# A change to a kernel

A Trainium2 kernel in raw Bass. Each change is traced through the code before it is run; then its result is given, and at the end why.

## The inputs

From the reference program:

~~~python
kernel_name = 'mk_gnn_preln_d2_gnn_r32_a035f3'
~~~

The reference program's inputs, by name, type and shape:

~~~text
x: float32 [50000, 128]
src: int32 [50000]
dst: int32 [50000]
edge_attr_50: float32 [50000, 50]
edge_weight: float32 [50000]
L1_gnn_We1: float32 [50, 128]
L1_gnn_be1: float32 [128]
L1_gnn_We2: float32 [128, 128]
L1_gnn_be2: float32 [128]
L1_gnn_Wn1: float32 [128, 128]
L1_gnn_bn1: float32 [128]
L1_gnn_Wn2: float32 [128, 128]
L1_gnn_bn2: float32 [128]
~~~

## The kernel

This version passes the check below. Parts that the changes do not touch are left out, as marked.

~~~python
import concourse.bass as bass
from concourse import mybir
from contextlib import ExitStack
ALU = mybir.AluOpType
ACT = mybir.ActivationFunctionType
F32 = mybir.dt.float32
F16 = mybir.dt.float16
BF16 = mybir.dt.bfloat16
I32 = mybir.dt.int32
N = 50000
D = 128
DE = 50
P = 128
Q = 32
T = N // P
TAIL = N - P * T
K = 10
NG = T // K
PAIRS = K // 2
RING = 8
ACT_K = 2
ACT_TILES = 8
AHEAD = {1: 4, 2: 6}
ZW = 132
EPS = 1e-5
MAGIC = float(0x5F3759DF)
NEWTON = 3
RSQRT_STEPS = 1 + 4 * NEWTON
assert NG * K == T and NG % 3 == 0 and NG % 2 == 1 and PAIRS > 2
assert ACT_TILES == K - 2 and RING % 2 == 0 and NG % 2 == 1 and 2 < NG % RING < RING and max(AHEAD.values()) <= RING - 2
class Steps:
    def __init__(self, sem, waited=None):
        self.eng, self.sem, self.start, self.n, self.waited = None, sem, 0, 0, waited
    def link(self, instruction, scalar=False):
        instruction.then_inc(self.sem, 1)
        self.n += 1
        self.eng.wait_ge(self.sem, self.start + self.n)
        if self.waited and scalar:
            self.eng.sem_inc(self.waited, 1)
    def enter(self, i, per_turn, first=0):
        self.before = self.start + self.n - first * per_turn
        self.start, self.n, self.per_turn = i * per_turn + self.before, 0, per_turn
    def leave(self, turns):
        assert self.n == self.per_turn, (self.n, self.per_turn)
        self.start, self.n = self.before + turns * self.per_turn, 0
def build(nc, x, src, dst, src_by_tile, dst_by_tile, attr_t, edge_weight, we1, be1, we2, be2, wn1, bn1, wn2, bn2, out):
    main = P * T
    with ExitStack() as ctx:
        def sb(name, shape, dt=F32):
            return ctx.enter_context(nc.sbuf_tensor(name, shape, dt))
        def sem(name):
            return ctx.enter_context(nc.semaphore(name))
        g_table = nc.dram_tensor("g_table", (N, D), F32).ap()
        z_table = nc.dram_tensor("z_table", (N + P, ZW), F32).ap()
        m_table = nc.dram_tensor("m_table", (N + P, D), F32).ap()
        def rows(table):
            return table[0:main, :].rearrange("(p t) d -> p t d", t=T)
        src_i, dst_i = sb("src_i", [P, T + 1], I32), sb("dst_i", [P, T + 1], I32)
# ... lines 59 to 63 left out
        before = sb("before", [P, 3 * P])
        spare_row = sb("spare_row", [P, 1])
        zeros = sb("zeros", [P, K * D])
        w1e, w2e, w1n, w2n = sb("w1e", [DE, D]), sb("w2e", [D, D]), sb("w1n", [D, D]), sb("w2n", [D, D])
        b1e, b1n = sb("b1e", [D, 1]), sb("b1n", [D, 1])
# ... lines 69 to 99 left out
        def layernorm_coefficients(e, steps, n, k, eps_d, dis, st, small, scale, shift):
            layernorm_scale(e, steps, n, k, eps_d, st, small, scale)
            return layernorm_shift(e, steps, n, k, dis, small, scale, shift)
        ln_steps = 5 + RSQRT_STEPS
        def pairs(tiles):
            return [range(j, min(j + 2, tiles)) for j in range(0, tiles, 2)]
        def size(g):
            if isinstance(g, int) and g >= NG:
                return (1, TAIL) if g == NG else (0, 0)
            return K, P
# ... lines 110 to 119 left out
        class LayernormNodes:
            def __init__(self, stack, name, table, eps_d, dis, ahead):
                def buf(name_, shape):
                    return stack.enter_context(nc.sbuf_tensor(name_ + name, shape, F32))
                def flag(name_):
                    return stack.enter_context(nc.semaphore(name_ + name))
# ... lines 126 to 131 left out
            def load(self, sp, g, i, b, tiles, n):
                sp.dma_start(self.rows[0:n, b, 0:tiles, :], node_rows(self.table, g, tiles)).then_inc(self.rows_in[b], 16)
            def stats(self, dve, g, i, b, js, n):
                dve.wait_ge(self.rows_in[b], i * 16 + 16)
                for j in js:
                    last = nc.vector.bn_stats(self.st[0:n, b * K + j, :], self.rows[0:n, b, j, 0:D])
                return last
            def norm(self, to, b, js, n):
                for j in js:
                    at = b * K + j
                    last = nc.scalar.activation(to[0:n, b, j, :], self.rows[0:n, b, j, 0:D], ACT.Relu,
                                                scale=self.coef[0:n, 0, at:at + 1], bias=self.coef[0:n, 1, at:at + 1])
                return last
# ... lines 145 to 176 left out
        def node_group_ahead(g, i, b, m):
            to = g + m, i + (b + m) // RING, (b + m) % RING, *size(g + m)
            return to if to[3] else None
# ... lines 180 to 186 left out
        with ExitStack() as ph:
            hot_q = ph.enter_context(nc.sbuf_tensor("hot_q", [P, 3, P, K], BF16))
            hot_r = ph.enter_context(nc.sbuf_tensor("hot_r", [P, 3, K, T + 1], BF16))
            iota_q = ph.enter_context(nc.sbuf_tensor("iota_q", [P, P, K], F16))
            q_short = ph.enter_context(nc.sbuf_tensor("q_short", [P, T + 1], F16))
            iota_r = ph.enter_context(nc.sbuf_tensor("iota_r", [P, T + 1], F16))
            q = ph.enter_context(nc.sbuf_tensor("q", [P, T + 1], F32))
            r = ph.enter_context(nc.sbuf_tensor("r", [P, T + 1], F32))
            t1 = ph.enter_context(nc.sbuf_tensor("t1", [P, T + 1], F32))
            i1 = ph.enter_context(nc.sbuf_tensor("i1", [P, T + 1], I32))
            rest, term = (ph.enter_context(nc.sbuf_tensor(n, [3 * Q, D], F32)) for n in ("rest", "term"))
            r_now = ph.enter_context(nc.sbuf_tensor("r_now1", [P, 3, K], F32))
            deg = ph.enter_context(nc.psum_tensor("deg", [P, 512], F32))
            edges_in, weights_in = ph.enter_context(nc.semaphore("edges_in")), sem("weights_in")
            pads_set, consts_set = ph.enter_context(nc.semaphore("pads_set")), sem("consts_set")
            rows_set = ph.enter_context(nc.semaphore("rows_set"))
            squares = ph.enter_context(nc.sbuf_tensor("squares", [P, ACT_K, T + 1], BF16))
            q_ready, r_ready = (ph.enter_context(nc.semaphore(n)) for n in ("q_ready", "r_ready"))
            squares_ready = ph.enter_context(nc.semaphore("squares_ready"))
            act_hots_ready = ph.enter_context(nc.semaphore("act_hots_ready"))
            hots_ready = ph.enter_context(nc.semaphore("hots_ready"))
            hots_used = ph.enter_context(nc.semaphore("hots_used"))
            block = ph.enter_context(nc.Block())
            PADS, CONSTS = 3, 9
            @block.sync
            def _(sp):
                sp.wait_ge(pads_set, PADS)
                for held, edges in ((src_i, src), (dst_i, dst), (ew, edge_weight)):
                    sp.dma_start(held[:, 0:T], edges[0:main].rearrange("(p t) -> p t", t=T)).then_inc(edges_in, 16)
                    sp.dma_start(held[0:TAIL, T:T + 1], edges[main:N].rearrange("(p t) -> p t", t=1)).then_inc(edges_in, 16)
                for held, w in ((w1e, we1), (w2e, we2), (w1n, wn1), (w2n, wn2)):
                    sp.dma_start(held[:, :], w[:, :]).then_inc(weights_in, 16)
                for held, b in ((b1e, be1), (b1n, bn1)):
                    sp.dma_start(held[:, :], b.rearrange("(p t) -> p t", t=1)).then_inc(weights_in, 16)
                for held, b in ((b2e, be2), (b2n, bn2)):
                    sp.dma_start(held[:, :], b.partition_broadcast(3 * Q)).then_inc(weights_in, 16)
                for b in range(RING):
                    nodes_1.load(sp, b, 0, b, K, P)
                sp.wait_ge(weights_in, 16 * 8)
                sp.wait_ge(consts_set, CONSTS)
                for b, (table, at, n) in enumerate(((z_table, N, P // 2), (z_table, N + P // 2, P // 2),
                                                    (m_table, main, TAIL // 2), (m_table, main + TAIL // 2, TAIL // 2))):
                    sp.dma_start(table[at:at + n, :], zeros[0:n, 0:table.shape[1]]).then_inc(stored[b], 16)
                for b in range(4, RING):
                    sp.dma_start(m_table[N + b:N + b + 1, :], zeros[0:1, 0:D]).then_inc(stored[b], 16)
            @block.gpsimd
            def _(pool):
                for held in (src_i, dst_i, ew):
                    nc.gpsimd.memset(held[:, T:T + 1], 0).then_inc(pads_set, 1)
                nc.gpsimd.iota(iota_q[:, :, :], [[1, P], [0, K]], base=0, channel_multiplier=0,
                               allow_small_or_imprecise_dtypes=True).then_inc(consts_set, 1)
                nc.gpsimd.iota(iota_r[:, :], [[1, T + 1]], base=0, channel_multiplier=0,
                               allow_small_or_imprecise_dtypes=True).then_inc(consts_set, 1)
                nc.gpsimd.iota(spare_row[:, :], [[0, 1]], base=N, channel_multiplier=1,
                               allow_small_or_imprecise_dtypes=True).then_inc(consts_set, 1)
                nc.gpsimd.memset(zeros[:, :], 0.0).then_inc(consts_set, 1)
                nc.gpsimd.memset(before[:, :], 1.0).then_inc(consts_set, 1)
                nc.gpsimd.memset(ident[:, :], 0.0).then_inc(consts_set, 1)
                pool.wait_ge(consts_set, 6)
                nc.gpsimd.affine_select(out=ident[:, :], in_=ident[:, :], compare_op=ALU.not_equal, fill=1.0, base=0,
                                        pattern=[[-1, P]], channel_multiplier=1).then_inc(consts_set, 1)
                for at in (0, 2 * P):
                    nc.gpsimd.affine_select(out=before[:, at:at + P], in_=before[:, at:at + P], compare_op=ALU.is_gt,
                                            fill=0.0, base=0, pattern=[[-1, P]],
                                            channel_multiplier=1).then_inc(consts_set, 1)
                pool_steps.eng = pool
                pool.wait_ge(weights_in, 16 * 8)
                for b2, terms in ((b2e, b2e_terms), (b2n, b2n_terms)):
                    pool_steps.link(nc.gpsimd.tensor_copy(rest[:, :], b2[:, :]))
                    for quadrant in range(3):
                        pool_steps.link(nc.gpsimd.tensor_copy(terms[:, 0:D], rest[:, :]))
                        for at in range(quadrant + 1, 3):
                            later = slice(at * Q, (at + 1) * Q)
                            pool_steps.link(nc.gpsimd.tensor_copy(term[later, :], terms[later, 0:D]))
                            pool_steps.link(nc.gpsimd.tensor_tensor(rest[later, :], rest[later, :], term[later, :],
                                                                    ALU.subtract))
                    pool_steps.link(nc.gpsimd.tensor_copy(terms[:, D:2 * D], terms[:, 0:D]))
                for b in range(0, AHEAD[1], 2):
                    nodes_1.coefficients(nc.gpsimd, pool_steps, b, b, b // 2, 2, K, P, "scale")
            @block.vector
            def _(dve):
                steps.eng = dve
                steps.link(nc.vector.memset(first_rows[:, :], 0.0))
                for at in range(0, 3 * Q, Q):
                    nc.vector.memset(first_rows[at:at + 1, :], 1.0).then_inc(rows_set, 1)
                dve.wait_ge(edges_in, 16 * 6)
                nc.vector.tensor_copy(src_f[:, :], src_i[:, :])
# ... lines 274 to 293 left out
                with dve.Fori(0, NG // 3) as i:
                    for b in range(3):
                        g = i * 3 + b
                        dve.wait_ge(hots_used, g + 1)
                        nc.vector.tensor_copy(r_now[:, b, :], r[:, bass.ds(g * K, K)]).then_inc(r_ready, 1)
                        nc.vector.tensor_tensor(
                            hot_q[:, b, :, :], iota_q[:, :, :],
# ... lines 301 to 322 left out
            @block.tensor
            def _(pe):
                pe.wait_ge(consts_set, CONSTS)
                pe.wait_ge(rows_set, 3)
                nc.tensor.matmul(deg[:, 0:T + 1], first_rows[:, :],
                                 zeros[0:3 * Q, 0:T + 1].bitcast(BF16)[:, 0:T + 1],
                                 start=True, stop=False, skip_group_check=True)
                pe.sem_inc(hots_used, 3)
                def count(g, b, tiles, n, last_of_all=False):
                    pe.wait_ge(hots_ready, g + 1)
                    for j in range(tiles):
                        if j == K - ACT_K:
                            pe.wait_ge(act_hots_ready, g + 1)
                        last = nc.tensor.matmul(deg[:, 0:T + 1], hot_q[0:n, b, :, j], hot_r[0:n, b, j, :],
                                                start=False, stop=last_of_all, skip_group_check=True)
                    last.then_inc(hots_used, 1)
                with pe.Fori(0, NG // 3) as i:
                    for b in range(3):
                        count(i * 3 + b, b, K, P)
                count(NG, 0, 1, TAIL, last_of_all=True)
            @block.scalar
            def _(act):
                act.wait_ge(consts_set, CONSTS)
                with act.Fori(0, NG // 3) as i:
                    for b in range(3):
                        g = i * 3 + b
                        act.wait_ge(r_ready, g + 1)
                        for m in range(ACT_K):
                            at = K - ACT_K + m
                            last = nc.scalar.activation(squares[:, m, :], iota_r[:, :], ACT.Square,
                                                        scale=-1.0, bias=r_now[:, b, at:at + 1])
                        last.then_inc(squares_ready, 1)
                        act.wait_ge(squares_ready, g + 1)
                        nc.scalar.activation(hot_r[:, b, K - ACT_K:K, :], squares[:, :, :], ACT.Relu,
                                             scale=-1.0, bias=1.0).then_inc(act_hots_ready, 1)
                        act.wait_ge(act_hots_ready, g + 1)
        with ExitStack() as ph:
            def buf(name, shape, dt=F32):
                return ph.enter_context(nc.sbuf_tensor(name, shape, dt))
            def flag(name):
                return ph.enter_context(nc.semaphore(name))
# ... lines 364 to 370 left out
            def _(sp):
                def group(g, i, b, tiles, n):
                    sp.wait_ge(z_ready, g + 1)
                    if to := node_group_ahead(g, i, b, RING):
                        nodes_1.load(sp, *to)
                    sp.dma_start(node_rows(g_table, g, tiles), gt[0:n, b, 0:tiles, :]).then_inc(stored[b], 16)
                    sp.dma_start(node_rows(z_table[0:N, :], g, tiles), zt[0:n, b, 0:tiles, :]).then_inc(stored[b], 16)
                with sp.Fori(0, NG // RING - 1) as i:
                    for b in range(RING):
                        group(i * RING + b, i, b, K, P)
                for g in range((NG // RING - 1) * RING, NG + 1):
                    group(g, g // RING, g % RING, *size(g))
                for b in range(RING):
                    sp.wait_ge(stored[b], 16 + 32 * len(range(b, NG + 1, RING)))
            @block.vector
            def _(dve):
                steps.eng = dve
                for b in range(RING):
                    nc.vector.memset(zt[:, b, :, D + 1:ZW], 0.0).then_inc(fill_set, 1)
                def group(g, i, b, tiles, n):
                    if to := node_group_ahead(g, i, b, AHEAD[1]):
                        nodes_1.stats(dve, *to[:3], range(to[3]), to[4]).then_inc(nodes_1.stats_ready, 1)
                    dve.wait_ge(stored[b], i * 32 + 16)
                    nc.vector.tensor_copy(zt[0:n, b, 0:tiles, D], d_all[0:n, bass.ds(g * K, tiles)])
                    steps.link(nc.vector.tensor_copy(s_now[0:n, b, 0:tiles], s_all[0:n, bass.ds(g * K, tiles)]))
                    dve.wait_ge(g_ready, g + 1)
                    for j in range(tiles):
                        last = nc.vector.scalar_tensor_tensor(
                            out=zt[0:n, b, j, 0:D], in0=xt[0:n, b, j, :], scalar=s_now[0:n, b, j:j + 1],
                            in1=gt[0:n, b, j, :], op0=ALU.mult, op1=ALU.add)
                    last.then_inc(z_ready, 1)
                node_groups(dve, group, steps, 1)
            @block.gpsimd
            def _(pool):
                nodes_1.pool_program(pool, "shift")
            @block.scalar
            def _(act):
                def group(g, i, b, tiles, n):
                    act.wait_ge(nodes_1.coef_ready, g + 1)
                    act.wait_ge(stored[b], i * 32 + 16)
                    nodes_1.norm(gt, b, range(tiles), n).then_inc(g_ready, 1)
                node_groups(act, group)
        def edge_layer(layer):
            mlp = layer == 2
            table, width, gather_i = (z_table, ZW, src_i) if mlp else (g_table, D, dst_i)
            key_f, keys_by_tile = (dst_f, dst_by_tile) if mlp else (src_f, src_by_tile)
            sums_table, sum_width = (m_table, D) if mlp else (z_table, ZW)
            with ExitStack() as ph:
                def buf(name, shape, dt=F32):
                    return ph.enter_context(nc.sbuf_tensor(f"{name}_{layer}", shape, dt))
                def bank(name):
                    return ph.enter_context(nc.psum_tensor(f"{name}_{layer}", [P, 2 * P], F32))
                def flag(name):
                    return ph.enter_context(nc.semaphore(f"{name}_{layer}"))
                got = buf("got", [P, 2, K, width])
                sums = buf("sums", [P, 2, K, sum_width])
                spread = buf("spread", [P, 2, K * P], I32)
                same = buf("same", [P, 2, PAIRS, 3 * P])
                dup = buf("dup", [P, K])
# ... lines 430 to 434 left out
                indices_staged = flag("indices_staged")
                spread_in = [flag(f"spread_in{b}") for b in range(2)]
                look = 2 if mlp else 1
                gathered = [[flag(f"gathered{b}_{k}") for k in range(1 if mlp else PAIRS)] for b in range(2)]
                compared = flag("compared")
                rows_picked = flag("rows_picked")
                summed = flag("summed")
                sums_ready = flag("sums_ready")
                sums_added = flag("sums_added")
                added = flag("added")
                waited = flag("waited")
                if mlp:
                    ea = buf("ea", [DE, 2, K * P])
                    hidden = buf("hidden", [P, 2, 2 * P])
                    normed = buf("normed", [P, 2, K, D])
# ... lines 450 to 453 left out
                    filter_p = [bank(f"filter_p{b}") for b in range(2)]
                    ea_in = [flag(f"ea_in{b}") for b in range(2)]
                    hid_summed = flag("hid_summed")
                    hid_ready = flag("hid_ready")
                    filter_ready, message_ready = flag("filter_ready"), flag("message_ready")
                    coef_ready, normed_ready = flag("coef_ready"), flag("normed_ready")
                else:
                    cleared, fill_set = flag("cleared"), flag("fill_set")
                block = ph.enter_context(nc.Block())
                def pairs(tiles):
                    return [range(j, min(j + 2, tiles)) for j in range(0, tiles, 2)]
                def groups(eng, group, per_turn=None):
                    with eng.Fori(0, NG // 2 - 1) as i:
                        if per_turn is not None:
                            steps.enter(i, per_turn)
                        for b in range(2):
                            group(i * 2 + b, i, b, K, P)
                    if per_turn is not None:
                        steps.leave(NG // 2 - 1)
                    for g in range(NG - 3, NG + 1):
                        group(g, g // 2, g % 2, *size(g))
                def size(g):
                    if isinstance(g, int) and g >= NG:
                        return (1, TAIL) if g == NG else (0, 0)
                    return K, P
                def pair_ahead(g, i, b, k, m):
                    g, i, b, k = (g + 1, i + b, 1 - b, k + m - PAIRS) if k + m >= PAIRS else (g, i, b, k + m)
                    tiles, n = size(g)
                    return (g * PAIRS + k, g, i, b, k, pairs(tiles)[k], n) if k < len(pairs(tiles)) else None
                @block.sync
                def _(sp):
                    def group(g, i, b, tiles, n):
                        at = bass.ds(g * (K * P), tiles * n)
                        sp.wait_ge(compared, g * PAIRS + 1)
                        sp.dma_start(spread[:, b, 0:tiles * n],
                                     keys_by_tile[at].partition_broadcast(P)).then_inc(spread_in[b], 16)
                        if mlp:
                            sp.wait_ge(hid_summed, g * PAIRS + 1)
                            sp.dma_start(ea[:, b, 0:tiles * n], attr_t[:, at]).then_inc(ea_in[b], 16)
                        elif tiles == K:
                            sp.dma_start(rows(m_table)[:, bass.ds(g * K, K), :],
                                         zeros[:, :].rearrange("p (k d) -> p k d", d=D)).then_inc(cleared, 16)
                    groups(sp, group)
                    if mlp:
                        for b in range(RING):
                            nodes_2.load(sp, b, 0, b, K, P)
                    else:
                        sp.wait_ge(cleared, 16 * NG)
                @block.gpsimd
                def _(pool):
                    pool.sem_inc(added, K - 1)
                    at = N + (P // 2 if mlp else 0)
                    pool.dma_start(m_table[at:at + P // 2, :], zeros[0:P // 2, 0:D]).then_inc(sums_added, 16)
                    def gather(b, j, n):
                        got_in = gathered[b][0 if mlp else j // 2]
                        pool.indirect_dma_start(got[0:n, b, j, :], None, table[:, :],
                                                bass.IndirectOffsetOnAxis(gather_at[0:n, b, j:j + 1], axis=0)
                                                ).then_inc(got_in, 16)
                    def group(g, i, b, tiles, n):
                        ahead, ahead_n = size(g + look)
                        to = b if mlp else 1 - b
                        for k, pair in enumerate(pairs(tiles)):
                            if k == 0 and ahead:
                                pool.wait_ge(indices_staged, g + (look + 1))
                                if mlp:
                                    pool.wait_ge(normed_ready, g + 1)
                                else:
                                    pool.wait_ge(summed, g * PAIRS + (PAIRS + 1))
                                pool.sem_inc(waited, 1)
                            for j in pair:
                                if j < ahead:
                                    gather(to, j, ahead_n)
                            pool.wait_ge(sums_added, (g * PAIRS + k) * 32 + 16)
                            pool.sem_inc(added, 1)
                            if k == 0:
                                pool.wait_ge(rows_picked, g + 1)
                            pool.wait_ge(sums_ready, g * PAIRS + (k + 3))
                            pool.sem_inc(waited, 1)
                            for j in pair:
                                pool.indirect_dma_start(
                                    sums_table[:, :], bass.IndirectOffsetOnAxis(sums_at[0:n, b, j:j + 1], axis=0),
                                    sums[0:n, b, j, :], None, compute_op=ALU.add).then_inc(sums_added, 16)
                    for g in range(look):
                        pool.wait_ge(indices_staged, g + 1)
                        for j in range(K):
                            gather(g, j, P)
                    groups(pool, group)
                    pool.wait_ge(sums_added, 16 * (T + 2))
                @block.vector
                def _(dve):
                    steps.eng = dve
                    dve.sem_inc(compared, PAIRS + 1)
                    if mlp:
                        dve.sem_inc(message_ready, 2)
                    def stage_indices(g, b, tiles, n):
                        nc.vector.tensor_copy(gather_at[0:n, b, 0:tiles],
                                              gather_i[0:n, bass.ds(g * K, tiles)]).then_inc(indices_staged, 1)
                    def stage_keys(g, i, b, tiles, n):
                        cols = bass.ds(g * K, tiles)
                        if not mlp:
                            nc.vector.tensor_copy(weight[0:n, b, 0:tiles], ew[0:n, cols])
                        steps.link(nc.vector.tensor_copy(key[0:n, b, 0:tiles], key_f[0:n, cols]))
                        dve.wait_ge(spread_in[b], i * 16 + 16)
                        dve.wait_ge(summed, g * PAIRS + 1)
                    def compare(g, b, k, tiles, n):
                        dve.wait_ge(compared, g * PAIRS + (k + PAIRS))
                        for m, j in enumerate(pairs(tiles)[k]):
                            others = n if tiles == 1 else (m + 1) * P
                            at = m * P
                            mine, theirs = key[0:n, b, j:j + 1], spread[0:n, b, 2 * k * P:2 * k * P + others]
                            if mlp:
                                nc.vector.tensor_scalar(same[0:n, b, k, at:at + others], theirs, mine, None,
                                                        ALU.is_equal)
                            else:
                                nc.vector.tensor_scalar(same[0:n, b, k, at:at + others], theirs, mine,
                                                        weight[0:n, b, j:j + 1], ALU.is_equal, ALU.mult)
                            last = nc.vector.scalar_tensor_tensor(
                                out=junk[0:n, (b + k) % 2, at:at + others], in0=theirs, scalar=mine,
                                in1=before[0:n, at:at + others], op0=ALU.is_equal, op1=ALU.mult,
                                accum_out=dup[0:n, j:j + 1])
                        last.then_inc(compared, 1)
                    def pick_rows(g, b, tiles, n):
                        dve.wait_ge(compared, g * PAIRS + (len(pairs(tiles)) + PAIRS + 1))
                        mine, many, way = key[0:n, b, 0:tiles], dup[0:n, 0:tiles], detour[0:n, 0:tiles]
                        steps.link(nc.vector.tensor_scalar(way, mine, -1.0, spare_row[0:n, :], ALU.mult, ALU.add))
                        steps.link(nc.vector.scalar_tensor_tensor(out=way, in0=many, scalar=1.0, in1=way,
                                                                  op0=ALU.min, op1=ALU.mult))
                        dve.wait_ge(added, g * PAIRS + PAIRS)
                        nc.vector.tensor_tensor(sums_at[0:n, b, 0:tiles], mine, way, ALU.add).then_inc(rows_picked, 1)
                    def norm(g, i, b, tiles, n):
                        dve.wait_ge(gathered[b][0], i * 16 * K + 16 * tiles)
                        nc.vector.tensor_scalar(eps_d[0:n, 0:tiles], got[0:n, b, 0:tiles, D], EPS, None, ALU.mult)
                        for j in range(tiles):
                            last = nc.vector.bn_stats(st[0:n, j, :], got[0:n, b, j, 0:D])
                        steps.link(last)
                        layernorm_coefficients(nc.vector, steps, n, tiles, eps_d[0:n, 0:tiles], None, st, small,
                                               coef[:, b, 0, :], coef[:, b, 1, :]).then_inc(coef_ready, 1)
                    def send(g, b, k, pair, n):
                        p = g * PAIRS + k
                        if k == 0:
                            dve.wait_ge(normed_ready, g + 1)
                        dve.wait_ge(filter_ready, p + 3)
                        dve.wait_ge(summed, p + PAIRS)
                        nc.vector.tensor_tensor(
                            message[0:n, (b + k) % 2, 0:len(pair), :], normed[0:n, b, pair[0]:pair[-1] + 1, :],
                            filter_p[(b + k) % 2][0:n, 0:len(pair) * D].rearrange("p (j d) -> p j d", d=D),
                            ALU.mult).then_inc(message_ready, 1)
                    def group(g, i, b, tiles, n):
                        nxt, nxt_n = size(g + 1)
                        if size(g + 2)[0]:
                            if not mlp:
                                for got_in in gathered[b]:
                                    dve.wait_ge(got_in, i * 32 + 32)
                            stage_indices(g + 2, b, *size(g + 2))
                        if nxt:
                            dve.wait_ge(rows_picked, g + 1)
                            stage_keys(g + 1, i + b, 1 - b, nxt, nxt_n)
                        for k in range(PAIRS):
                            if mlp and k < len(pairs(tiles)):
                                send(g, b, k, pairs(tiles)[k], n)
                            if k < len(pairs(nxt)):
                                compare(g + 1, 1 - b, k, nxt, nxt_n)
                            if mlp and nxt and k == 2:
                                norm(g + 1, i + b, 1 - b, nxt, nxt_n)
                        if nxt:
                            pick_rows(g + 1, 1 - b, nxt, nxt_n)
# ... lines 620 to 624 left out
                    pick_rows(0, 0, K, P)
                    if mlp:
                        norm(0, 0, 0, K, P)
                    groups(dve, group, 2 * (3 + (1 + ln_steps if mlp else 0)))
                    if mlp:
                        for b in range(AHEAD[2]):
                            nodes_2.stats(dve, b, 0, b, range(K), P).then_inc(nodes_2.stats_ready, 1)
# ... lines 632 to 634 left out
                def _(act):
                    act.sem_inc(sums_ready, 2)
                    if mlp:
                        act.sem_inc(hid_ready, 2)
                    else:
                        for b in range(2):
                            nc.scalar.activation(sums[:, b, :, D:ZW], zeros[:, 0:K * (ZW - D)].rearrange(
                                "p (k d) -> p k d", k=K), ACT.Copy).then_inc(fill_set, 1)
                        act.wait_ge(fill_set, 2)
                    def norm(g, b, tiles, n):
                        act.wait_ge(coef_ready, g + 1)
                        for j in range(tiles):
                            last = nc.scalar.activation(
                                normed[0:n, b, j, :], got[0:n, b, j, 0:D], ACT.Relu,
                                scale=coef[0:n, b, 0, j:j + 1], bias=coef[0:n, b, 1, j:j + 1])
                        last.then_inc(normed_ready, 1)
                    def hide(p, g, i, b, k, pair, n):
                        act.wait_ge(hid_summed, p + (PAIRS + 2))
                        act.wait_ge(filter_ready, p + 1)
                        nc.scalar.activation(hidden[:, (b + k) % 2, 0:len(pair) * n],
                                             hidden_p[(b + k) % 2][:, 0:len(pair) * n], ACT.Silu,
                                             bias=b1e[:, 0:1]).then_inc(hid_ready, 1)
                    def group(g, i, b, tiles, n):
                        for k, pair in enumerate(pairs(tiles)):
                            p = g * PAIRS + k
                            if mlp and (to := pair_ahead(g, i, b, k, 2)):
                                hide(*to)
                            act.wait_ge(summed, p + (PAIRS + 2))
                            act.wait_ge(added, p + 1)
                            nc.scalar.activation(
                                sums[0:n, b, pair[0]:pair[-1] + 1, 0:D],
                                pair_sums[(b + k) % 2][0:n, 0:len(pair) * D].rearrange("p (j d) -> p j d", d=D),
                                ACT.Copy).then_inc(sums_ready, 1)
                            if mlp and k == 3 and size(g + 1)[0]:
                                norm(g + 1, 1 - b, *size(g + 1))
                    if mlp:
                        hide(*pair_ahead(0, 0, 0, 0, 0))
                        hide(*pair_ahead(0, 0, 0, 0, 1))
                        norm(0, 0, K, P)
                    groups(act, group)
                    if mlp:
                        act.wait_ge(nodes_2.coef_ready, 1)
                        nodes_2.norm(on, 0, range(ACT_TILES), P).then_inc(h_ready, 1)
                @block.tensor
                def _(pe):
                    pe.sem_inc(summed, PAIRS + 1)
                    if mlp:
                        pe.sem_inc(hid_summed, PAIRS + 1)
                        pe.sem_inc(filter_ready, 2)
                    def hide(p, g, i, b, k, pair, n):
                        if k == 0:
                            pe.wait_ge(ea_in[b], i * 16 + 16)
                        pe.wait_ge(hid_ready, p + 1)
                        cols = len(pair) * n
                        nc.tensor.matmul(hidden_p[(b + k) % 2][:, 0:cols], w1e[:, :],
                                         ea[:, b, 2 * k * P:2 * k * P + cols],
                                         start=True, stop=True).then_inc(hid_summed, 1)
                    def make_filter(p, g, i, b, k, pair, n):
                        bank_ = filter_p[(b + k) % 2]
                        pe.wait_ge(message_ready, p + 1)
                        nc.tensor.matmul(bank_[0:n, 0:len(pair) * D], first_rows[:, 0:n], b2e_terms[:, 0:len(pair) * D],
                                         start=True, stop=False, skip_group_check=True)
                        pe.wait_ge(hid_ready, p + 3)
                        for m in range(len(pair)):
                            last = nc.tensor.matmul(bank_[0:n, m * D:(m + 1) * D],
                                                    hidden[:, (b + k) % 2, m * n:(m + 1) * n], w2e[:, :],
                                                    start=False, stop=(m == len(pair) - 1), skip_group_check=True)
                        last.then_inc(filter_ready, 1)
                    def group(g, i, b, tiles, n):
                        for k, pair in enumerate(pairs(tiles)):
                            p = g * PAIRS + k
                            if mlp:
                                if to := pair_ahead(g, i, b, k, 2):
                                    hide(*to)
                                if to := pair_ahead(g, i, b, k, 1):
                                    make_filter(*to)
                                pe.wait_ge(message_ready, p + 3)
                                data = [message[0:n, (b + k) % 2, m, :] for m in range(len(pair))]
                            else:
                                pe.wait_ge(gathered[b][k], i * 32 + 16 * len(pair))
                                data = [got[0:n, b, j, :] for j in pair]
                            pe.wait_ge(compared, p + (PAIRS + 2))
                            pe.wait_ge(sums_ready, p + 1)
                            bank_, same_ = pair_sums[(b + k) % 2], same[0:n, b, k, :]
                            last = nc.tensor.matmul(bank_[0:n, 0:D], same_[:, 0:n], data[0],
                                                    start=True, stop=(len(pair) == 1))
                            if len(pair) == 2:
                                nc.tensor.matmul(bank_[:, 0:D], same_[:, P:2 * P], data[1], start=False, stop=True)
                                last = nc.tensor.matmul(bank_[:, D:2 * D], same_[:, 2 * P:3 * P], data[1],
                                                        start=True, stop=True)
                            last.then_inc(summed, 1)
                    if mlp:
                        hide(*pair_ahead(0, 0, 0, 0, 0))
                        hide(*pair_ahead(0, 0, 0, 0, 1))
                        make_filter(*pair_ahead(0, 0, 0, 0, 0))
                    groups(pe, group)
        nodes_1_stack.close()
        edge_layer(1)
# ... lines 733 to 736 left out
        with ExitStack() as ph:
            def buf(name, shape, dt=F32):
                return ph.enter_context(nc.sbuf_tensor(name, shape, dt))
            def flag(name):
                return ph.enter_context(nc.semaphore(name))
            def banks(name):
                return [ph.enter_context(nc.psum_tensor(f"{name}{b}", [P, 2 * P], F32)) for b in range(2)]
            mn, r_now = buf("mn", [P, RING, K, D]), buf("r_now", [P, RING, K])
            x1 = buf("x1", [P, RING // 2, 2, K - ACT_TILES, D])
            zn = nodes_2.rows
            mt, hidden = buf("mt", [P, 2, 2 * P]), buf("hidden5", [P, 2, 2 * P])
            mt_p, hidden_p, out_p = banks("mt_p"), banks("hidden5_p"), banks("out_p")
# ... lines 749 to 751 left out
            turned, mt_ready = flag("turned"), flag("mt_ready")
            hid_summed, hid_ready = flag("hid5_summed"), flag("hid5_ready")
            branch_summed, branch_added = flag("branch_summed"), flag("branch_added")
            block = ph.enter_context(nc.Block())
            def pair_ahead(g, i, b, k, m):
                if k + m >= PAIRS:
                    g, i, b, k = g + 1, i + (b + 1) // RING, (b + 1) % RING, k + m - PAIRS
                else:
                    k = k + m
                tiles, n = size(g)
                return (g * PAIRS + k, i, b, k, pairs(tiles)[k], n) if k < len(pairs(tiles)) else None
            @block.sync
            def _(sp):
                def load(g, i, b, tiles, n):
                    sp.dma_start(mn[0:n, b, 0:tiles, :], node_rows(m_table[0:N, :], g, tiles)).then_inc(sums_in[b], 16)
                for b in range(RING):
                    load(b, 0, b, K, P)
                    if b == 0:
                        for spare in range(RING):
                            sp.dma_start(z_table[N + spare:N + spare + 1, :], zeros[0:1, 0:ZW]
                                         ).then_inc(rows_out[spare], 16)
                def group(g, i, b, tiles, n):
                    sp.wait_ge(out_ready, g + 1)
                    if to := node_group_ahead(g, i, b, RING):
                        load(*to)
                        nodes_2.load(sp, *to)
                    sp.dma_start(node_rows(out, g, tiles), on[0:n, b, 0:tiles, :]).then_inc(rows_out[b], 16)
                with sp.Fori(0, NG // RING - 1) as i:
                    for b in range(RING):
                        group(i * RING + b, i, b, K, P)
                for g in range((NG // RING - 1) * RING, NG + 1):
                    group(g, g // RING, g % RING, *size(g))
                for b in range(RING):
                    sp.wait_ge(rows_out[b], 16 + 16 * len(range(b, NG + 1, RING)))
            @block.gpsimd
            def _(pool):
                def norm(g, i, b, many):
                    pool.wait_ge(nodes_2.coef_ready, g + many)
                    for m in range(many):
                        pool.wait_ge(rows_out[b + m], i * 16 + 16)
                    pool.sem_inc(pool_waited, 1)
                    here, x1_ = on[:, b:b + many, ACT_TILES:K, :], x1[:, b // 2, 0:many, :, :]
                    for m in range(many):
                        for j in range(ACT_TILES, K):
                            at = (b + m) * K + j
                            nc.gpsimd.tensor_scalar(on[:, b + m, j, :], zn[:, b + m, j, 0:D],
                                                    nodes_2.coef[:, 0, at:at + 1], nodes_2.coef[:, 1, at:at + 1],
                                                    ALU.mult, ALU.add)
                    for m in range(many):
                        columns = bass.ds((g + m) * K + ACT_TILES, K - ACT_TILES)
                        last = nc.gpsimd.tensor_tensor(
                            x1_[:, m, :, :], zn[:, b + m, ACT_TILES:K, 0:D],
                            r_all[:, columns].unsqueeze(2).to_broadcast([P, K - ACT_TILES, D]), ALU.mult)
                    pool_steps.link(last, scalar=True)
                    pool_steps.link(nc.gpsimd.tensor_scalar(here, here, 0.0, None, ALU.max))
                    nc.gpsimd.tensor_tensor(here, here, x1_, ALU.add).then_inc(pool_h_ready, many)
                nodes_2.pool_program(pool, None, norm, 2)
            @block.vector
            def _(dve):
                steps.eng = dve
                dve.sem_inc(branch_added, 2)
                def stage_r(g, i, b, tiles, n):
                    nc.vector.tensor_copy(r_now[0:n, b, 0:tiles],
                                          r_all[0:n, bass.ds(g * K, tiles)]).then_inc(r_staged, 1)
                def group(g, i, b, tiles, n):
                    def add_x1(k):
                        dve.wait_ge(branch_added, g * PAIRS + (k + 3))
                        for j in pairs(tiles)[k]:
                            last = nc.vector.scalar_tensor_tensor(
                                out=on[0:n, b, j, :], in0=zn[0:n, b, j, 0:D], scalar=r_now[0:n, b, j:j + 1],
                                in1=on[0:n, b, j, :], op0=ALU.mult, op1=ALU.add)
                        return last
                    if to := node_group_ahead(g, i, b, 1):
                        stage_r(*to)
                    dve.wait_ge(r_staged, g + 1)
                    dve.wait_ge(h_ready, g + 1)
                    ahead = node_group_ahead(g, i, b, AHEAD[2])
                    for k, js in enumerate(pairs(tiles)):
                        here = on[0:n, b, js[0]:js[-1] + 1, :]
                        if js[0] == ACT_TILES:
                            dve.wait_ge(pool_h_ready, g + 1)
                        dve.wait_ge(branch_summed, g * PAIRS + (k + 3))
                        nc.vector.tensor_tensor(here, out_p[(b + k) % 2][0:n, 0:len(js) * D].rearrange(
                            "p (j d) -> p j d", d=D), here, ALU.add).then_inc(branch_added, 1)
                        if k:
                            last = add_x1(k - 1)
                            if js[0] == ACT_TILES:
                                last.then_inc(out_ready, 1)
                        if ahead and k < len(pairs(ahead[3])):
                            last = nodes_2.stats(dve, *ahead[:3], pairs(ahead[3])[k], ahead[4])
                            if k == len(pairs(ahead[3])) - 1:
                                last.then_inc(nodes_2.stats_ready, 1)
                    if tiles == 1:
                        add_x1(0).then_inc(out_ready, 1)
                stage_r(0, 0, 0, K, P)
                node_groups(dve, group)
            @block.scalar
            def _(act):
                act.sem_inc(hid_ready, 2)
                def turn(p, i, b, k, js, n):
                    act.wait_ge(turned, p + 1)
                    act.wait_ge(hid_summed, p + 1)
                    nc.scalar.activation(mt[:, (b + k) % 2, 0:len(js) * n], mt_p[(b + k) % 2][:, 0:len(js) * n],
                                         ACT.Copy).then_inc(mt_ready, 1)
                def hide(p, i, b, k, js, n):
                    act.wait_ge(hid_summed, p + 3)
                    act.wait_ge(branch_summed, p + 1)
                    nc.scalar.activation(hidden[:, (b + k) % 2, 0:len(js) * n], hidden_p[(b + k) % 2][:, 0:len(js) * n],
                                         ACT.Silu, bias=b1n[:, 0:1]).then_inc(hid_ready, 1)
                def norm_turns(tiles):
                    mine = range(min(tiles, ACT_TILES))
                    cuts = [len(mine) * k // PAIRS for k in range(PAIRS + 1)] if tiles == K else [0] + [1] * PAIRS
                    return [mine[cuts[k]:cuts[k + 1]] for k in range(PAIRS)]
                def group(g, i, b, tiles, n):
                    nxt = node_group_ahead(g, i, b, 1)
                    for k in range(len(pairs(tiles))):
                        if to := pair_ahead(g, i, b, k, 2):
                            turn(*to)
                        if to := pair_ahead(g, i, b, k, 1):
                            hide(*to)
                        if nxt and (js := norm_turns(nxt[3])[k]):
                            if k == 0:
                                act.wait_ge(nodes_2.coef_ready, g + 2)
                                act.wait_ge(rows_out[nxt[2]], nxt[1] * 16 + 16)
                            last = nodes_2.norm(on, nxt[2], js, nxt[4])
                            if js[-1] == min(nxt[3], ACT_TILES) - 1:
                                last.then_inc(h_ready, 1)
                turn(*pair_ahead(0, 0, 0, 0, 0))
                turn(*pair_ahead(0, 0, 0, 0, 1))
                hide(*pair_ahead(0, 0, 0, 0, 0))
                node_groups(act, group)
            @block.tensor
            def _(pe):
                pe.sem_inc(hid_summed, 2)
                pe.sem_inc(branch_summed, 2)
                def turn(p, i, b, k, js, n):
                    if k == 0:
                        pe.wait_ge(sums_in[b], i * 16 + 16)
                    for m, j in enumerate(js):
                        last = nc.tensor.transpose(mt_p[(b + k) % 2][:, m * n:(m + 1) * n], mn[0:n, b, j, :],
                                                   ident[0:n, 0:n])
                    last.then_inc(turned, 1)
                def hide(p, i, b, k, js, n):
                    pe.wait_ge(mt_ready, p + 1)
                    pe.wait_ge(hid_ready, p + 1)
                    nc.tensor.matmul(hidden_p[(b + k) % 2][:, 0:len(js) * n], w1n[:, :],
                                     mt[:, (b + k) % 2, 0:len(js) * n],
                                     start=True, stop=True).then_inc(hid_summed, 1)
                def group(g, i, b, tiles, n):
                    for k, js in enumerate(pairs(tiles)):
                        p, bank_ = g * PAIRS + k, out_p[(b + k) % 2]
                        if to := pair_ahead(g, i, b, k, 2):
                            turn(*to)
                        if to := pair_ahead(g, i, b, k, 1):
                            hide(*to)
                        pe.wait_ge(branch_added, p + 1)
                        nc.tensor.matmul(bank_[0:n, 0:len(js) * D], first_rows[:, 0:n], b2n_terms[:, 0:len(js) * D],
                                         start=True, stop=False, skip_group_check=True)
                        pe.wait_ge(hid_ready, p + 3)
                        for m in range(len(js)):
                            last = nc.tensor.matmul(bank_[0:n, m * D:(m + 1) * D],
                                                    hidden[:, (b + k) % 2, m * n:(m + 1) * n], w2n[:, :],
                                                    start=False, stop=(m == len(js) - 1), skip_group_check=True)
                        last.then_inc(branch_summed, 1)
                turn(*pair_ahead(0, 0, 0, 0, 0))
                turn(*pair_ahead(0, 0, 0, 0, 1))
                hide(*pair_ahead(0, 0, 0, 0, 0))
                node_groups(pe, group)
INPUTS = ["x", "src", "dst", "src_by_tile", "dst_by_tile", "attr_t", "edge_weight", "L1_gnn_We1", "L1_gnn_be1",
          "L1_gnn_We2", "L1_gnn_be2", "L1_gnn_Wn1", "L1_gnn_bn1", "L1_gnn_Wn2", "L1_gnn_bn2"]
def kernel(**inputs):
# ... lines 923 to 931 left out
    inputs["attr_t"] = by_tile(inputs["edge_attr_50"]).T
    nc = bacc.Bacc("TRN2", target_bir_lowering=False, num_devices=1)
    arrays, args = {}, []
    for name in INPUTS:
        a = np.ascontiguousarray(inputs[name])
        arrays[f"in_{name}"] = a
        args.append(nc.dram_tensor(f"in_{name}", a.shape, mybir.dt.from_np(a.dtype), kind="ExternalInput").ap())
    args.append(nc.dram_tensor("out", (N, D), F32, kind="ExternalOutput").ap())
# ... lines 940 to 942 left out
~~~

## The check

Each version is built for the chip and then run in the instruction-level simulator with its race detector on. The run must end, and the outputs must be finite and agree with the reference within bounds. A version can fail by a data race, a semaphore race, a deadlock, NaN or inf, wrong values, a read of memory that it has not written, or a refusal by the build. The simulator fills memory that was never written with NaN and refuses most reads of bytes that still belong to an earlier tile.

## Change 1, to the kernel above

~~~diff
--- before.py
+++ after.py
@@ -19,6 +19,7 @@
 PAIRS = K // 2
 RING = 8
 ACT_K = 2
+PACE = 2
 ACT_TILES = 8
 AHEAD = {1: 4, 2: 6}
 ZW = 132
@@ -483,22 +484,25 @@
                 @block.sync
                 def _(sp):
                     def group(g, i, b, tiles, n):
-                        at = bass.ds(g * (K * P), tiles * n)
-                        sp.wait_ge(compared, g * PAIRS + 1)
-                        sp.dma_start(spread[:, b, 0:tiles * n],
-                                     keys_by_tile[at].partition_broadcast(P)).then_inc(spread_in[b], 16)
-                        if mlp:
-                            sp.wait_ge(hid_summed, g * PAIRS + 1)
-                            sp.dma_start(ea[:, b, 0:tiles * n], attr_t[:, at]).then_inc(ea_in[b], 16)
-                        elif tiles == K:
-                            sp.dma_start(rows(m_table)[:, bass.ds(g * K, K), :],
-                                         zeros[:, :].rearrange("p (k d) -> p k d", d=D)).then_inc(cleared, 16)
+                        for k, pair in enumerate(pairs(tiles)):
+                            sp.wait_ge(added, g * PAIRS + (k + PACE))
+                            sp.wait_ge(compared, g * PAIRS + (k + 1))
+                            held = slice(2 * k * P, 2 * k * P + len(pair) * n)
+                            at = bass.ds(g * (K * P) + 2 * k * P, len(pair) * n)
+                            sp.dma_start(spread[:, b, held],
+                                         keys_by_tile[at].partition_broadcast(P)).then_inc(spread_in[b], 16)
+                            if mlp:
+                                sp.wait_ge(hid_summed, g * PAIRS + (k + 1))
+                                sp.dma_start(ea[:, b, held], attr_t[:, at]).then_inc(ea_in[b], 16)
+                            elif tiles == K:
+                                sp.dma_start(rows(m_table)[:, bass.ds(g * K + 2 * k, 2), :],
+                                             zeros[:, 0:2 * D].rearrange("p (k d) -> p k d", d=D)).then_inc(cleared, 16)
                     groups(sp, group)
                     if mlp:
                         for b in range(RING):
                             nodes_2.load(sp, b, 0, b, K, P)
                     else:
-                        sp.wait_ge(cleared, 16 * NG)
+                        sp.wait_ge(cleared, 16 * NG * PAIRS)
                 @block.gpsimd
                 def _(pool):
                     pool.sem_inc(added, K - 1)
@@ -553,7 +557,7 @@
                         if not mlp:
                             nc.vector.tensor_copy(weight[0:n, b, 0:tiles], ew[0:n, cols])
                         steps.link(nc.vector.tensor_copy(key[0:n, b, 0:tiles], key_f[0:n, cols]))
-                        dve.wait_ge(spread_in[b], i * 16 + 16)
+                        dve.wait_ge(spread_in[b], i * 16 * PAIRS + 16 * len(pairs(tiles)))
                         dve.wait_ge(summed, g * PAIRS + 1)
                     def compare(g, b, k, tiles, n):
                         dve.wait_ge(compared, g * PAIRS + (k + PAIRS))
@@ -683,7 +687,7 @@
                         pe.sem_inc(filter_ready, 2)
                     def hide(p, g, i, b, k, pair, n):
                         if k == 0:
-                            pe.wait_ge(ea_in[b], i * 16 + 16)
+                            pe.wait_ge(ea_in[b], i * 16 * PAIRS + 16 * len(pairs(size(g)[0])))
                         pe.wait_ge(hid_ready, p + 1)
                         cols = len(pair) * n
                         nc.tensor.matmul(hidden_p[(b + k) % 2][:, 0:cols], w1e[:, :],
~~~

### Trace

1. The hunks in order.
 - Hunk 1: adds the constant `PACE = 2`.
 - Hunk 2: the `edge_layer` sync program. One `spread` load per group becomes one per pair, and so do the `ea` load and the `m_table` clear. A new wait on `added` comes first. The waits on `compared` and `hid_summed` become per pair, and the final wait on `cleared` becomes `16 * NG * PAIRS`.
 - Hunk 3: `stage_keys` waits for `spread_in[b]` at `i * 16 * PAIRS + 16 * len(pairs(tiles))`.
 - Hunk 4: the PE `hide` waits for `ea_in[b]` at the matching count.
 No buffer, bank or semaphore is new.

2. Constants: T = 50000 // 128 = 390, TAIL = 80, K = 10, NG = 39, PAIRS = 5. A full group has 5 pairs of 2 tiles. Group 39 has one tile of 80 edges, so one pair of length 1.

3. Slices in hunk 2. For k = 0, `held` is columns 0:256 and `at` starts at g*1280. For k = 4, `held` is 1024:1280 and `at` starts at g*1280+1024. The five together cover the old 1280 columns. For the tail, `held` = 0:80 and `at` has 80 elements starting at 49920, ending at 50000. The clear takes tile columns g*10+2k and the next one, sourced from `zeros[:, 0:256]`, viewed as 2 by 128, matching the destination. Shapes and bounds close.

4. Counts of `spread_in[b]`. Slot 1, group 1: i+b gives 0+0 in `stage_keys(g + 1, i + b, 1 - b, ...)`, so the wait is 80, five DMAs of 16. Group 3: 160. Group 39 (i = 19): 19*80 + 16 = 1536; groups 1, 3, ..., 37 are 19 groups at 80, plus 16. Group 38 in slot 0: 1520 + 80 = 1600. Several DMAs share the semaphore, and the Trainium skill's DMA page warns that intermediate values prove nothing. Here each wait is for the total of everything issued so far. Could a DMA of group g+2 add early? Its first load needs `compared >= (g+2)*5 + 1`; with 6 preset this means 5g+5 compares finished, all of group g, which come after that group's wait. The count closes, and so does the reuse of `spread`.

5. `ea_in[b]`: the same arithmetic, using `size(g)[0]`. SP's wait `hid_summed >= 5g + k + 1` with 6 preset (`PAIRS + 1`) means 5(g-2) + 5 + k hides done at g >= 2, so all of group g-2 has been read. No overwrite hazard on `ea`.

6. `cleared`: 39 groups times 5 DMAs times 16 = 3120 = `16 * NG * PAIRS`. The tail group issues none (`elif tiles == K`). Closed.

7. The new wait, `sp.wait_ge(added, g * PAIRS + (k + PACE))`. Writers of `added`: `pool.sem_inc(added, K - 1)` gives 9. Then, per pair p, the pool does `pool.wait_ge(sums_added, (g * PAIRS + k) * 32 + 16)` followed by `pool.sem_inc(added, 1)`. The first spare-row DMA supplies the 16. So after passing pair p, `added` = 10 + p, and passing pair p requires the scatters of all pairs below p to have landed. Thresholds: group 0 needs 2..6, met by the preset 9. Group 1 needs 7, 8, 9, 10, 11 for k = 0..4. The value 10 arrives when the pool passes pair 0, needing only the 16. The value 11 arrives only when the pool passes pair 1, after pair 0's two scatters land. In general (g, 4) needs 5g+6, so the pool must pass pair 5(g-1)+1: pair 0 of group g-1 must be fully scattered. Question: can that happen before `stage_keys(g)` has finished its wait for all five loads of group g?

8. Layer 1 (`mlp` false), g = 1. Pair 0 of group 0 reaches the scatter through: the gather of group 0 (issued before `groups(pool, group)`); PE waiting `gathered[0][0]`, `compared >= 7` (compare of group 0) and `sums_ready >= 1` (preset 2); ACT waiting `summed >= 7` and `added >= 1`; the pool waiting `rows_picked >= 1` (`pick_rows(0, 0, K, P)`) and `sums_ready >= 3`. The calls that stage and compare group 0 are among the left-out lines just before that `pick_rows`; it itself waits for `compared >= 11`, all of group 0. None of these needs `stage_keys(1)`. At k = 0 the pool also waits `indices_staged >= 2` and `summed >= 6`; the latter is the preset, and index staging for group 1 belongs to the same left-out prologue. So on the printed lines layer 1 has no cycle through the new wait. A middle trip, g = 20: (20, 4) needs 106, pool passing pair 96 = (19, 1), again independent of `stage_keys(20)`, since layer 1 multiplies gathered rows straight away.

9. Layer 2 (`mlp` true), g = 1. Here PE uses `message`: `pe.wait_ge(message_ready, p + 3)`. DVE presets 2 (`dve.sem_inc(message_ready, 2)`), so pair 0 needs one completed `send`. Where is it issued? In DVE `group(0, ...)` the order is `stage_indices(g + 2, ...)`, `dve.wait_ge(rows_picked, g + 1)`, `stage_keys(g + 1, i + b, 1 - b, nxt, nxt_n)`, and only then the loop `for k in range(PAIRS)` with `send(g, b, k, ...)`. `stage_keys(1)` contains `dve.wait_ge(spread_in[b], ...)` = 80 on slot 1.

10. Following the chain with values. SP issues group 0 freely: `added` 9 >= 6, `compared` 6 >= 5, `hid_summed` 6 >= 5. Group 1, k = 0..2 needs `added` 7..9, met. k = 3 needs 10, met when the pool passes pair 0 after `normed_ready >= 1`. k = 4 needs 11. At this point `spread_in[1]` can reach at most 64, so DVE stays in `stage_keys(1)`. `send(0, ..., 0, ...)` is not issued, and `message_ready` stays at 2. PE stays at `message_ready >= 3`, so `summed` stays at its preset 6. ACT's `act.wait_ge(summed, 7)` is unmet, so `sums_ready` stays at 2. The pool, having passed pair 0's `added`, waits `sums_ready >= 3`. It cannot scatter pair 0, so it never reaches pair 1's `sem_inc`. `added` stays at 10 and SP waits for 11. The circle is closed: SP, pool, ACT, PE, DVE, SP.

11. Could anything else raise `added` or `message_ready`? `added` is raised only by the pool's preset and its loop line; `message_ready` only by the preset and `send`. `added` is created per layer and `message_ready` only in layer 2, so layer 1's counts are not carried over. Any `sends` ahead of `groups(dve, group, ...)` in the left-out lines? A `send` of pair 0 there would duplicate the one in `group(0)` and make every later count run one ahead, contradicting `message_ready >= p + 1` as the bank guard; the printed loop sends every pair itself.

12. A second blockage of the same kind: `ea` for (1, 4) needs `hid_summed >= 10`. PE before its stall at pair 0 has hidden pairs 0, 1 and 2, giving 9. It would wait too, but it sits behind the `spread` load of (1, 4) and is not what DVE waits for. The earlier `ea` of (1, 3) needs 9 and passes.

13. Weighing. Slices, semaphore totals and buffer reuse hold, and layer 1 runs through the new wait. In layer 2 the cycle of step 10 depends on no timing and is met at the first group. No output is stored before it. The forecast is a deadlock in the second edge layer, with SP waiting for `added >= 11` at group 1, pair 4.

Verdict before the run: it deadlocks (chance of passing: 4 in 100).

### Result

The version deadlocked.

~~~text
DeadlockException: Deadlock detected!
simulate(): machine quiescent with 5 timeline(s) still parked — deadlock:
  Core 0: ACT waits for PE, PE waits for DVE, DVE waits for SP, SP waits for PL, PL waits for ACT.
  The program has branches, so an instruction said to be still to come may never run.
  Core 0: ACT is stuck at I-5517 (RegisterAlu, just before kernel.py:668): summed_2 (Sem176) is 6 and must be >= 7. PE I-5817 (Matmult, kernel.py:727) would add 1, but comes 4 instructions after I-5810, where PE is stuck; 25 more instructions would add to it.
  Core 0: PE is stuck at I-5810 (RegisterAlu, just before kernel.py:723): message_ready_2 (Sem186) is 2 and must be >= 3. DVE I-4625 (TensorTensor, kernel.py:601) would add 1, but comes 4 instructions after I-9998, where DVE is stuck; 25 more instructions would add to it.
  Core 0: DVE is stuck at I-9998 (FusedRegOps, just after kernel.py:559): spread_in1_2 (Sem171) is 64 and must be >= 80. SP I-3816 (DMACopy, kernel.py:492) adds 16 on each pass of its loop, and SP is stuck in that loop at I-3855; 10 more instructions would add to it.
  Core 0: SP is stuck at I-3855 (EventSemaphore, just before kernel.py:492): added_2 (Sem179) is 10 and must be >= 11. PL I-4046 (EventSemaphore, just after kernel.py:513) adds 1 on each pass of its loop, and PL is stuck in that loop at I-4051; 25 more instructions would add to it.
  ... the rest is left out
~~~

## Trying a fix

Steps 9 and 10 found this fault: `added_2` stops at 10 below 11, `spread_in1_2` at 64 below 80, `message_ready_2` at 2 and `summed_2` at 6. `PACE = 2` must ask one pair less, so that the last load precedes the first scatter of the preceding group.

~~~diff
--- before.py
+++ after.py
@@ -20,5 +20,5 @@
 RING = 8
 ACT_K = 2
-PACE = 2
+PACE = 1
 ACT_TILES = 8
 AHEAD = {1: 4, 2: 6}
~~~

Load (g, 4) now needs `added` 5g+5, reached when the pool passes pair 0 of group g-1. That needs the scatters of group g-2, whose sends precede `stage_keys(g)`. The `ea` load (g, 3) needs hides through (g-1, 2), issued before PE waits for that group's first message; (g, 4) is not needed until (g-1, 3). Totals and reuse guards are unchanged. The remaining risk is a later race that the deadlock hid. Chance of passing: 88 in 100.

The patched version passed the check.

The run ended with all checks met; it was not run on a chip. The patch cures the fault and keeps the splits and the wait on `added`, now one pair looser. "must ask one pair less" is too strong: waiting for the `spread` loads pair by pair in DVE's `compare`, with a semaphore for each load in flight, could also serve, untried. "the last load precedes the first scatter" holds in layer 2, where the first `send` of group g-1 comes after the wait in `stage_keys(g)` for all five loads; in layer 1, where no `send` stands between them, the load only no longer waits for that scatter.

## Why change 1 failed

A load that an engine awaits before issuing work must not itself wait for the completion of that work. Here, in layer 2, DVE awaits all the loads of group g in `stage_keys` before the first `send` of group g-1, so pacing may not reach a scatter of group g-1. Before the change, SP's `spread` load waited only on `compared`, for compares of group g-2, which DVE finishes earlier.

The circle follows from the code on every schedule. The Trainium skill's page on debugging hangs lists unsatisfiable semaphore waits as a cause, so a chip would hang too (not run).

The trace in hindsight. Steps 9 and 10 decided it.

Step 7 is false in "needing only the 16": at pair 0 the pool also waits first for `indices_staged`, and for `normed_ready` >= 1 in layer 2 or `summed` >= 6 in layer 1. In layer 2 the former is 3, supplied by `stage_indices(2)` before `stage_keys(1)`, so the conclusion stands.

Steps 8 and 11 leaned on left-out prologue lines; the stop in layer 2 and the count of `message_ready` there settle them.

Step 12 is wrong to call its wait for 10 a second blockage of the same kind. The patched version leaves that wait alone and passes: the (1, 4) `spread` load is issued ahead of it, so once `added` lets that load go, DVE can go on and PE can reach ten.

To carry over. When a load is paced by a consumer's progress counter, compute the threshold of the last piece that a prefetching engine waits for, and check that the counter can reach it before that engine issues the work which advances it.
